# Serialising the GpSimd set-up instructions in a raw Bass multi-head attention kernel

A Trainium2 kernel in raw Bass, reviewed for correctness before it was run.

## The reference

~~~python
import numpy as np
import jax
import jax.numpy as jnp
def _softmax(x, axis=-1):
    return jax.nn.softmax(x, axis=axis)
def _gelu(x):
    return jax.nn.gelu(x, approximate=True)
def _silu(x):
    return jax.nn.silu(x)
def _sigmoid(x):
    return jax.nn.sigmoid(x)
def _layernorm(x, axis=-1, eps=1e-05):
    m = jnp.mean(x, axis=axis, keepdims=True)
    v = jnp.var(x, axis=axis, keepdims=True)
    return (x - m) / jnp.sqrt(v + eps)
def _scatter_add(tgt, idx, src, axis=0):
    return tgt.at[idx].add(src)
def _segment_sum(src, seg, n):
    return jax.ops.segment_sum(src, seg, n)
kernel_name = 'mk_rec_standalone_d1_rec_r8_6da5a6'
def setup_inputs(seed: int=0):
    np.random.seed(seed)
    _w = jnp.asarray
    def _rec_inputs():
        import jax
        import jax.numpy as jnp
        _rk = jax.random.key(seed)
        r_x = -0.000125008 + 0.999885 * jax.random.normal(jax.random.fold_in(_rk, 1), (512, 64, 128), jnp.float32)
        return r_x
    r_x = _rec_inputs()
    def _L0_rec_setup():
        import jax, jax.numpy as jnp
        import numpy as np
        B, N, D = (512, 64, 128)
        H, ATT = (8, 32)
        SCALE = ATT ** (-0.5)
        key = jax.random.key(seed)
        k1, k2, k3, k4, k5 = jax.random.split(key, 5)
        x = jax.random.normal(k1, (B, N, D), dtype=jnp.float32)
        W_Q = jax.random.normal(k2, (H, D, ATT), dtype=jnp.float32) * (2.0 / (D + ATT)) ** 0.5
        W_K = jax.random.normal(k3, (H, D, ATT), dtype=jnp.float32) * (2.0 / (D + ATT)) ** 0.5
        W_V = jax.random.normal(k4, (H, D, ATT), dtype=jnp.float32) * (2.0 / (D + ATT)) ** 0.5
        W_res = jax.random.normal(k5, (D, H * ATT), dtype=jnp.float32) * (2.0 / (D + H * ATT)) ** 0.5
        return {'x': x, 'W_Q': W_Q, 'W_K': W_K, 'W_V': W_V, 'W_res': W_res}
    _L0_rec_all = _L0_rec_setup()
    _L0_rec_in = {k: v for k, v in _L0_rec_all.items() if k in ('W_Q', 'W_K', 'W_V', 'W_res')}
    del _L0_rec_all
    return {'r_x': r_x, 'L0_rec_W_Q': _L0_rec_in['W_Q'], 'L0_rec_W_K': _L0_rec_in['W_K'], 'L0_rec_W_V': _L0_rec_in['W_V'], 'L0_rec_W_res': _L0_rec_in['W_res']}
def reference(r_x, L0_rec_W_Q, L0_rec_W_K, L0_rec_W_V, L0_rec_W_res):
    import jax
    import jax.numpy as jnp
    def _L0_rec_ref(x, W_Q, W_K, W_V, W_res):
        import jax, jax.numpy as jnp
        import numpy as np
        B, N, D = (512, 64, 128)
        H, ATT = (8, 32)
        SCALE = ATT ** (-0.5)
        Q = jnp.einsum('bnd,hdk->bhnk', x, W_Q)
        K = jnp.einsum('bnd,hdk->bhnk', x, W_K)
        V = jnp.einsum('bnd,hdk->bhnk', x, W_V)
        scores = jnp.einsum('bhnk,bhmk->bhnm', Q, K) * SCALE
        attn = jax.nn.softmax(scores, axis=-1)
        ctx = jnp.einsum('bhnm,bhmk->bhnk', attn, V)
        ctx = ctx.transpose(0, 2, 1, 3).reshape(x.shape[0], x.shape[1], H * ATT)
        res = x @ W_res
        return jax.nn.relu(ctx + res)
    y = _L0_rec_ref(r_x, L0_rec_W_Q, L0_rec_W_K, L0_rec_W_V, L0_rec_W_res)
    return y
_drawn_inputs = setup_inputs
def setup_inputs(seed=0):
    import zlib
    import numpy as np
    out = dict(_drawn_inputs(seed))
    spreads = {}
    factors = {}
    for name, (base, spread) in spreads.items():
        noise = np.random.default_rng([zlib.crc32(name.encode()), seed]).standard_normal(out[name].shape)
        drawn = base * np.exp(spread * noise) if base else spread * noise
        out[name] = jnp.asarray(drawn.astype(out[name].dtype))
    for name, factor in factors.items():
        out[name] = (out[name] * factor).astype(out[name].dtype)
    return out
~~~

## The kernel before

This version failed with a data race:

~~~text
RaceCondition: Serialization hazard (Pool instruction with Q7 core 2 writing SBUF partitions 32-47 then Pool instruction with Q7 core 0 writing SBUF partitions 32-47): the earlier instruction is Pool instruction #10 and engine Pool is only synchronized with Pool instructions through #8 when the current instruction issues; two Q7 cores both reading, or both writing, the same 16 SBUF partitions at the same time can corrupt data and hang the Pool engine (seen on trn2 hardware). Make the Pool engine wait for the earlier instruction's completion before it issues the current one.
Earlier instruction:
I-119 :  PL TensorScalarAffineSelect out=[dt.float32@identity_set:[[128, 128], [1, 128]]] in=[R[Pool_val_1065353216_120], dt.float32@identity_set:[[128, 128], [1, 128]]] base=0 pattern=[[-1, 128]] channel_multiplier=1 compare_op=AluOpType.not_equal fill_value=nan 
Current instruction:
I-123 :  PL Memset out=[dt.float32@parity_set+65:[[2, 32], [1, 1]]] mode=Const constant=1065353216 
~~~

~~~python
import concourse.bass as bass
from concourse import mybir
from contextlib import ExitStack
def build_attention_program(nc: bass.Bass, x_t: bass.AP, w_t: bass.AP, out: bass.AP):
    fp32 = mybir.dt.float32
    fp32r = mybir.dt.float32r
    ALU = mybir.AluOpType
    ACT = mybir.ActivationFunctionType
    AX = mybir.AxisListType
    D, TOKENS = x_t.shape
    F = out.shape[1]
    N, ATT = 64, 32
    H = F // ATT
    HP = H // 2
    SCALE = float(ATT) ** -0.5
    TILE = 128
    TB = TILE // N
    GT = 4
    GROUP = GT * TILE
    GROUPS = TOKENS // GROUP
    TILES = TOKENS // TILE
    CHUNKS = F // 128
    QK = 2 * CHUNKS
    PLAN = [[], [(1, 0)], [(1, 1), (0, 0)], [(0, 1)]]
    QK_BEFORE = [0, 0, 1, 3]
    IN_ORDER = [one for plan in PLAN for one in plan]
    BODY = 2 * GT
    TURNS = (TILES - 2) // BODY
    ctx = ExitStack()
    with ctx:
        def sb(name, shape, dt=fp32):
            return ctx.enter_context(nc.sbuf_tensor(name, shape, dt))
        def bank(name):
            return ctx.enter_context(nc.psum_tensor(name, [128, 512], fp32))
        def sem(name):
            return ctx.enter_context(nc.semaphore(name))
        w_in = sb("w_in", [128, 4 * F])
        w_hi = sb("w_hi", [128, 4 * F], fp32r)
        w_lo = sb("w_lo", [128, 4 * F], fp32r)
        x_in = [sb(f"x_in{p}", [128, GROUP]) for p in range(2)]
        x_hi = [sb(f"x_hi{p}", [128, GROUP], fp32r) for p in range(2)]
        x_lo = [sb(f"x_lo{p}", [128, GROUP], fp32r) for p in range(2)]
        qT = [sb(f"qT{p}", [128, CHUNKS, GROUP]) for p in range(2)]
        kT = [sb(f"kT{p}", [128, CHUNKS, 2, GROUP]) for p in range(2)]
        probs = [sb(f"probs{p}", [128, H, N]) for p in range(2)]
        row_max = [sb(f"row_max{p}", [128, H]) for p in range(2)]
        probs_t = sb("probs_t", [128, HP, TILE])
        v_blocks = [sb(f"v_blocks{p}", [128, TB, HP, 2, ATT + 1]) for p in range(2)]
        inv_sum = sb("inv_sum", [128, H])
        head_out = sb("head_out", [128, H, ATT])
        out_sb = [sb(f"out_sb{p}", [128, GT, F]) for p in range(2)]
        identity = sb("identity", [128, 128])
        parity = sb("parity", [128, 2])
        qk_bank = [bank(f"qk_bank{i}") for i in range(2)]
        score_bank = [bank(f"score_bank{i}") for i in range(2)]
        probs_t_bank = bank("probs_t_bank")
        v_bank = bank("v_bank")
        ctx_bank = bank("ctx_bank")
        res_bank = bank("res_bank")
        ctx_psum = ctx_bank[:, 0:H * (ATT + 1)].rearrange("p (h e) -> p h e", h=H)
        w_loaded = sem("w_loaded")
        x_loaded = [sem(f"x_loaded{p}") for p in range(2)]
        stored = [sem(f"stored{p}") for p in range(2)]
        zeroed = sem("zeroed")
        constants = sem("constants")
        w_rounded = sem("w_rounded")
        w_split = sem("w_split")
        x_rounded = sem("x_rounded")
        x_split = sem("x_split")
        qk_projected = sem("qk_projected")
        qk_copied = sem("qk_copied")
        scores_begun = sem("scores_begun")
        scored = sem("scored")
        maxed = sem("maxed")
        scores_shifted = sem("scores_shifted")
        exped = sem("exped")
        transposed = sem("transposed")
        probs_t_copied = sem("probs_t_copied")
        v_projected = sem("v_projected")
        v_copied = sem("v_copied")
        res_projected = sem("res_projected")
        attended = sem("attended")
        inverted = sem("inverted")
        scaled = sem("scaled")
        res_added = sem("res_added")
        finished = sem("finished")
        block = ctx.enter_context(nc.Block())
        def tile(turn, s):
            return turn * BODY + s
        def group(turn, s):
            return turn * (BODY // GT) + s // GT
        LAST = ((TILES - 1) // BODY, (TILES - 1) % BODY)
        def side(s):
            return (s // GT) % 2
        def reaches(count, least):
            return not isinstance(count, int) or count >= least
        def run_tiles(eng, step):
            step(0, 0)
            with eng.Fori(0, TURNS) as turn:
                for s in range(1, BODY + 1):
                    step(turn, s)
            for t in range(TURNS * BODY + 1, TILES):
                step(t // BODY, t % BODY)
        @block.sync
        def _(sp):
            def load(g, p):
                sp.dma_start(x_in[p][:, :], x_t[:, bass.ds(g * GROUP, GROUP)]).then_inc(x_loaded[p], 16)
            def store(g, p):
                sp.wait_ge(finished, g * GT + GT)
                rows = out[bass.ds(g * GROUP, GROUP), :].rearrange("(t p) f -> p t f", p=TILE)
                sp.dma_start(rows, out_sb[p][:, :, :]).then_inc(stored[p], 16)
            sp.dma_start(w_in[:, :], w_t).then_inc(w_loaded, 16)
            load(0, 0)
            load(1, 1)
            with sp.Fori(0, GROUPS // 2 - 1) as turn:
                for p in range(2):
                    sp.wait_ge(x_split, turn * 2 + (p + 1))
                    load(turn * 2 + (p + 2), p)
                    store(turn * 2 + p, p)
            for p in range(2):
                store(GROUPS - 2 + p, p)
            for p in range(2):
                sp.wait_ge(stored[p], 16 * (GROUPS // 2))
        @block.gpsimd
        def _(pool):
            nc.gpsimd.memset(identity[:, :], 0.0)
            nc.gpsimd.memset(parity[:, :], 0.0)
            for p in range(2):
                last = nc.gpsimd.memset(v_blocks[p][:, :, :, :, :], 0.0)
            last.then_inc(zeroed, 1)
            pool.wait_ge(zeroed, 1)
            nc.gpsimd.affine_select(out=identity[:, :], in_=identity[:, :], compare_op=ALU.not_equal, fill=1.0,
                                    base=0, pattern=[[-1, 128]], channel_multiplier=1)
            for q in range(4):
                nc.gpsimd.memset(parity[32 * q:32 * q + 32, q % 2:q % 2 + 1], 1.0)
            for p in range(2):
                for j in range(2):
                    last = nc.gpsimd.memset(v_blocks[p][64 * j:64 * j + 64, :, :, j, ATT:ATT + 1], 1.0)
            last.then_inc(constants, 1)
        @block.tensor
        def _(pe):
            def three_products(psum, w_cols, x_cols, p, x_stationary):
                for n, (w, x) in enumerate(((w_lo, x_hi[p]), (w_hi, x_lo[p]), (w_hi, x_hi[p]))):
                    stationary, moving = w[:, w_cols], x[:, x_cols]
                    if x_stationary:
                        stationary, moving = moving, stationary
                    last = nc.tensor.matmul(psum, stationary, moving, start=(n == 0), stop=(n == 2))
                return last
            def project_qk(turn, s, done, is_k, c):
                g = group(turn, s)
                pe.wait_ge(x_split, g + 1)
                if reaches(g, 1) or done >= 2:
                    pe.wait_ge(qk_copied, g * QK + (done - 1))
                col = is_k * F + c * 128
                three_products(qk_bank[done % 2][:, :], slice(col, col + 128), slice(0, GROUP),
                               side(s), False).then_inc(qk_projected, 1)
            def scores(turn, s):
                p, u, t = side(s), s % GT, tile(turn, s)
                if u == 0:
                    pe.wait_ge(qk_copied, group(turn, s) * QK + QK)
                if reaches(t, 2):
                    pe.wait_ge(scores_shifted, t - 1)
                pe.sem_inc(scores_begun, 1)
                for b in range(TB):
                    tok = slice(u * TILE + b * N, u * TILE + b * N + N)
                    for hp in range(HP):
                        rows = slice(64 * (hp % 2), 64 * (hp % 2) + 64)
                        last = nc.tensor.matmul(
                            score_bank[s % 2][64 * b:64 * b + 64, 128 * hp:128 * hp + 128],
                            qT[p][rows, hp // 2, tok], kT[p][rows, hp // 2, :, tok], start=True, stop=True)
                last.then_inc(scored, 1)
            def transposes(turn, s):
                pe.wait_ge(exped, tile(turn, s) + 1)
                for hp in range(HP):
                    last = nc.tensor.transpose(probs_t_bank[:, 128 * hp:128 * hp + 128],
                                               probs[s % 2][:, 2 * hp:2 * hp + 2, :].rearrange("p h m -> p (h m)"),
                                               identity[:, :])
                last.then_inc(transposed, 1)
            def project_v(turn, s):
                t, u = tile(turn, s), s % GT
                if reaches(t, 1):
                    pe.wait_ge(v_copied, t)
                three_products(v_bank[:, 0:F], slice(2 * F, 3 * F), slice(u * TILE, u * TILE + TILE),
                               side(s), True).then_inc(v_projected, 1)
            def project_res(turn, s):
                t, u = tile(turn, s), s % GT
                if reaches(t, 1):
                    pe.wait_ge(res_added, t)
                three_products(res_bank[:, 0:F], slice(3 * F, 4 * F), slice(u * TILE, u * TILE + TILE),
                               side(s), True).then_inc(res_projected, 1)
            def attend(turn, s):
                t = tile(turn, s)
                if reaches(t, 1):
                    pe.wait_ge(scaled, t)
                pe.wait_ge(v_copied, t + 1)
                pe.wait_ge(probs_t_copied, t + 1)
                for b in range(TB):
                    for hp in range(HP):
                        last = nc.tensor.matmul(
                            ctx_psum[64 * b:64 * b + 64, 2 * hp:2 * hp + 2, :],
                            probs_t[:, hp, 64 * b:64 * b + 64], v_blocks[s % 2][:, b, hp, :, :],
                            start=True, stop=True)
                last.then_inc(attended, 1)
            def step(turn, s):
                scores(turn, s)
                if not isinstance(turn, int) or group(turn, s) + 1 < GROUPS:
                    for n, (is_k, c) in enumerate(PLAN[s % GT]):
                        project_qk(turn, s + GT, QK_BEFORE[s % GT] + n, is_k, c)
                more = reaches(tile(turn, s), 1)
                if more:
                    transposes(turn, s - 1)
                project_v(turn, s)
                if more:
                    project_res(turn, s - 1)
                    attend(turn, s - 1)
            pe.wait_ge(constants, 1)
            pe.wait_ge(w_split, 1)
            for n, (is_k, c) in enumerate(IN_ORDER):
                project_qk(0, 0, n, is_k, c)
            run_tiles(pe, step)
            transposes(*LAST)
            project_res(*LAST)
            attend(*LAST)
        @block.scalar
        def _(act):
            def copy_qk(turn, s, done, is_k, c):
                g, p = group(turn, s), side(s)
                act.wait_ge(qk_projected, g * QK + (done + 1))
                if done == 0 and reaches(g, 2):
                    act.wait_ge(scored, g * GT - GT)
                if is_k:
                    for j in range(2):
                        last = nc.scalar.activation(kT[p][:, c, j, :], qk_bank[done % 2][:, :], ACT.Copy,
                                                    scale=parity[:, j:j + 1])
                else:
                    last = nc.scalar.activation(qT[p][:, c, :], qk_bank[done % 2][:, :], ACT.Copy)
                last.then_inc(qk_copied, 1)
            def copy_probs_t(turn, s):
                act.wait_ge(transposed, tile(turn, s) + 1)
                nc.scalar.activation(probs_t[:, :, :], probs_t_bank[:, :].rearrange("p (c n) -> p c n", c=HP),
                                     ACT.Copy).then_inc(probs_t_copied, 1)
            def copy_v(turn, s):
                t = tile(turn, s)
                act.wait_ge(v_projected, t + 1)
                if reaches(t, 2):
                    act.wait_ge(attended, t - 1)
                for b in range(TB):
                    v = v_bank[64 * b:64 * b + 64, 0:F].rearrange("p (c j k) -> p j c k", c=HP, j=2)
                    for j in range(2):
                        last = nc.scalar.activation(v_blocks[s % 2][64 * j:64 * j + 64, b, :, j, 0:ATT],
                                                    v[:, j, :, :], ACT.Copy)
                last.then_inc(v_copied, 1)
            def exp(turn, s):
                t = tile(turn, s)
                act.wait_ge(scores_shifted, t + 1)
                nc.scalar.activation(probs[s % 2][:, :, :], probs[s % 2][:, :, :], ACT.Exp,
                                     scale=SCALE).then_inc(exped, 1)
            def step(turn, s):
                todo = []
                if not isinstance(turn, int) or group(turn, s) + 1 < GROUPS:
                    todo = [(QK_BEFORE[s % GT] + n, is_k, c) for n, (is_k, c) in enumerate(PLAN[s % GT])]
                for what in todo:
                    if what[0] == QK - 1:
                        copy_qk(turn, s + GT, *what)
                if reaches(tile(turn, s), 1):
                    copy_probs_t(turn, s - 1)
                copy_v(turn, s)
                exp(turn, s)
                for what in todo:
                    if what[0] != QK - 1:
                        copy_qk(turn, s + GT, *what)
            act.wait_ge(constants, 1)
            for n, (is_k, c) in enumerate(IN_ORDER):
                copy_qk(0, 0, n, is_k, c)
            run_tiles(act, step)
            copy_probs_t(*LAST)
        @block.vector
        def _(dve):
            def split_x(turn, s):
                g, p = group(turn, s), side(s)
                dve.wait_ge(x_loaded[p], turn * 16 + (s // BODY) * 16 + 16)
                if reaches(g, 2):
                    dve.wait_ge(res_projected, g * GT - GT)
                nc.vector.tensor_copy(x_hi[p][:, :], x_in[p][:, :]).then_inc(x_rounded, 1)
                dve.wait_ge(x_rounded, g + 1)
                nc.vector.tensor_tensor(x_lo[p][:, :], x_in[p][:, :], x_hi[p][:, :].bitcast(fp32),
                                        ALU.subtract).then_inc(x_split, 1)
            def shift(turn, s):
                t = tile(turn, s)
                dve.wait_ge(scored, t + 1)
                sc = score_bank[s % 2][:, :].rearrange("p (h m) -> p h m", h=H)
                nc.vector.tensor_reduce(out=row_max[s % 2][:, :], in_=sc, axis=AX.X, op=ALU.max).then_inc(maxed, 1)
                dve.wait_ge(maxed, t + 1)
                if reaches(t, 2):
                    dve.wait_ge(transposed, t - 1)
                nc.vector.tensor_tensor(probs[s % 2][:, :, :], sc,
                                        row_max[s % 2][:, :].unsqueeze(2).to_broadcast([128, H, N]),
                                        ALU.subtract).then_inc(scores_shifted, 1)
            def finish(turn, s):
                t, p, u = tile(turn, s), side(s), s % GT
                dve.wait_ge(attended, t + 1)
                nc.vector.reciprocal(inv_sum[:, :], ctx_psum[:, :, ATT]).then_inc(inverted, 1)
                dve.wait_ge(inverted, t + 1)
                nc.vector.tensor_tensor(head_out[:, :, :], ctx_psum[:, :, 0:ATT],
                                        inv_sum[:, :].unsqueeze(2).to_broadcast([128, H, ATT]),
                                        ALU.mult).then_inc(scaled, 1)
                if u == 0 and reaches(t, 2 * GT):
                    dve.wait_ge(stored[p], turn * 16 + (s // BODY) * 16)
                dve.wait_ge(scaled, t + 1)
                dve.wait_ge(res_projected, t + 1)
                o = out_sb[p][:, u, :]
                nc.vector.tensor_tensor(o, res_bank[:, 0:F], head_out[:, :, :].rearrange("p h k -> p (h k)"),
                                        ALU.add).then_inc(res_added, 1)
                dve.wait_ge(res_added, t + 1)
                nc.vector.tensor_scalar(o, o, 0.0, None, ALU.max).then_inc(finished, 1)
            def step(turn, s):
                shift(turn, s)
                if s % GT == 0 and (not isinstance(turn, int) or group(turn, s) + 1 < GROUPS):
                    split_x(turn, s + GT)
                if reaches(tile(turn, s), 1):
                    finish(turn, s - 1)
            dve.wait_ge(w_loaded, 16)
            nc.vector.tensor_copy(w_hi[:, :], w_in[:, :]).then_inc(w_rounded, 1)
            dve.wait_ge(w_rounded, 1)
            nc.vector.tensor_tensor(w_lo[:, :], w_in[:, :], w_hi[:, :].bitcast(fp32),
                                    ALU.subtract).then_inc(w_split, 1)
            split_x(0, 0)
            run_tiles(dve, step)
            finish(*LAST)
def kernel(r_x, L0_rec_W_Q, L0_rec_W_K, L0_rec_W_V, L0_rec_W_res):
    import numpy as np
    import concourse.bacc as bacc
    from concourse.bass_utils import run_bass_kernel_spmd
    B, N, D = r_x.shape
    H, _, ATT = L0_rec_W_Q.shape
    F = H * ATT
    x_t = np.ascontiguousarray(np.asarray(r_x).reshape(B * N, D).transpose(1, 0))
    per_head = [np.asarray(w).transpose(1, 0, 2).reshape(D, F) for w in (L0_rec_W_Q, L0_rec_W_K, L0_rec_W_V)]
    w_t = np.ascontiguousarray(np.concatenate(per_head + [np.asarray(L0_rec_W_res)], axis=1))
    nc = bacc.Bacc("TRN2", target_bir_lowering=False, num_devices=1)
    x_dram = nc.dram_tensor("x_t", x_t.shape, mybir.dt.float32, kind="ExternalInput").ap()
    w_dram = nc.dram_tensor("w_t", w_t.shape, mybir.dt.float32, kind="ExternalInput").ap()
    out_dram = nc.dram_tensor("out", (B * N, F), mybir.dt.float32, kind="ExternalOutput").ap()
    build_attention_program(nc, x_dram, w_dram, out_dram)
    r = run_bass_kernel_spmd(nc, [{"x_t": x_t, "w_t": w_t}], core_ids=[0])
    return r.results[0]["out"].reshape(B, N, F)
~~~

## The change

The kernel computes eight-head attention plus a residual projection and ReLU over 512 batches of 64 tokens, with every engine programmed by hand and ordered by semaphores. This version makes the constant set-up on GpSimd strictly sequential. A helper, `in_turn`, attaches an increment of `pool_steps` to each instruction and makes the engine wait for it before issuing the next. The last memset signals `constants`, which releases TensorE and ScalarE.

~~~diff
--- before.py
+++ after.py
@@ -60,9 +60,9 @@
         ctx_psum = ctx_bank[:, 0:H * (ATT + 1)].rearrange("p (h e) -> p h e", h=H)
         w_loaded = sem("w_loaded")
         x_loaded = [sem(f"x_loaded{p}") for p in range(2)]
         stored = [sem(f"stored{p}") for p in range(2)]
-        zeroed = sem("zeroed")
+        pool_steps = sem("pool_steps")
         constants = sem("constants")
         w_rounded = sem("w_rounded")
         w_split = sem("w_split")
         x_rounded = sem("x_rounded")
@@ -122,21 +122,27 @@
             for p in range(2):
                 sp.wait_ge(stored[p], 16 * (GROUPS // 2))
         @block.gpsimd
         def _(pool):
-            nc.gpsimd.memset(identity[:, :], 0.0)
-            nc.gpsimd.memset(parity[:, :], 0.0)
+            count = 0
+            def in_turn(instruction):
+                nonlocal count
+                count += 1
+                instruction.then_inc(pool_steps, 1)
+                pool.wait_ge(pool_steps, count)
+            in_turn(nc.gpsimd.memset(identity[:, :], 0.0))
+            in_turn(nc.gpsimd.memset(parity[:, :], 0.0))
             for p in range(2):
-                last = nc.gpsimd.memset(v_blocks[p][:, :, :, :, :], 0.0)
-            last.then_inc(zeroed, 1)
-            pool.wait_ge(zeroed, 1)
-            nc.gpsimd.affine_select(out=identity[:, :], in_=identity[:, :], compare_op=ALU.not_equal, fill=1.0,
-                                    base=0, pattern=[[-1, 128]], channel_multiplier=1)
+                in_turn(nc.gpsimd.memset(v_blocks[p][:, :, :, :, :], 0.0))
+            in_turn(nc.gpsimd.affine_select(out=identity[:, :], in_=identity[:, :], compare_op=ALU.not_equal,
+                                            fill=1.0, base=0, pattern=[[-1, 128]], channel_multiplier=1))
             for q in range(4):
-                nc.gpsimd.memset(parity[32 * q:32 * q + 32, q % 2:q % 2 + 1], 1.0)
+                in_turn(nc.gpsimd.memset(parity[32 * q:32 * q + 32, q % 2:q % 2 + 1], 1.0))
             for p in range(2):
                 for j in range(2):
                     last = nc.gpsimd.memset(v_blocks[p][64 * j:64 * j + 64, :, :, j, ATT:ATT + 1], 1.0)
+                    if (p, j) != (1, 1):
+                        in_turn(last)
             last.then_inc(constants, 1)
         @block.tensor
         def _(pe):
             def three_products(psum, w_cols, x_cols, p, x_stationary):
~~~

## The check

The check is the build for the chip, then a run in the instruction-level simulator with its race detector on. The run must end, and the outputs must be finite and agree with the reference within bounds. The ways it can end:

A. it passes
B. a data race: two accesses to the same memory (SBUF, PSUM or DRAM) that nothing orders, a PSUM bank conflict among them
C. a semaphore race: a wait that different increments can meet, or an increment or clear that is not ordered with a wait and can change what the wait sees
D. deadlock or hang: instructions wait on each other for ever, whether the build finds the cycle, the simulator stops, or the run times out
E. NaN or inf turns up in an output or on the way
F. wrong values: finite, but they differ from the reference by more than the check allows
G. a read of memory that was never written or still holds another tile's data, or an access out of bounds
H. the build refuses the kernel: no space, an operand or instruction that the hardware rules do not allow, or a check of the builder such as low-precision accumulation
I. the chip stops the program with an error

## The review, before the run

**GpSimd set-up (the changed area).** `in_turn` covers the identity memset (1), parity (2), both `v_blocks` (3, 4), `affine_select` (5), four parity bands (6–9) and three ones-columns (10–12). The thirteenth instruction is excluded by `(p, j) != (1, 1)` and carries `constants` instead. Each wait equals the count just incremented, and only Pool increments `pool_steps`. No two Pool instructions overlap, so differing core-to-partition assignments cannot meet. When `constants` is 1, Pool has already waited for everything earlier. Both `pe.wait_ge(constants, 1)` and `act.wait_ge(constants, 1)` are met. No reference to `zeroed` remains.

**Trip counts.** TILES=256, BODY=8 and TURNS=31. One step, then 31×8, then tiles 249–255, makes 256. Group 63 is split at turn 30, s=8. It is projected in the tail steps (31,1..3), and steps (31,4..7) skip. On turn 0, symbolic waits such as `t - 1` at s=1 evaluate to 0, never negative.

**Inputs.** `x_loaded[p]` waits for 16·(g//2+1). The reload waits for `x_split`, so one load per buffer is in flight. `split_x` reuses `x_hi`/`x_lo` after `res_projected >= 4g-4`, the last reader of group g-2. TensorE issues that reader after the group's QK and V products.

**QK banks.** `qk_copied >= g*QK + (done - 1)` gives the count after the previous user of `qk_bank[done % 2]`: 4g-1 for done=0 and 4g+2 for done=3. `qT`/`kT` reuse waits for `scored >= 4g-4`.

**Scores and probabilities.** `score_bank[s % 2]` is rewritten after `scores_shifted >= t-1`. `probs` is rewritten after `transposed >= t-1`. `probs_t_bank` has no direct wait, but `exped >= t+1` comes from an ACT instruction issued after `copy_probs_t(t-1)`. The single `probs_t` is protected because `transposed(t)` follows `attend(t-1)` in TensorE order.

**V, context, residual.** `v_copied >= t`, `attended >= t-1`, `scaled >= t` and `res_added >= t` each name the last reader of the buffer being rewritten. VectorE waits on `maxed`, `inverted`, `scaled` and `res_added` for its own dependent pairs.

**Output.** `stored[p] >= 16*(g//2)` at u=0 protects `out_sb`. A store waits for `finished >= 4g+4`. SP ends at 16·32=512 per side.

**Deadlock.** PE step t needs ACT and DVE work from step t-1, or step-t work whose PE input was issued earlier in the same step. For example, `attend(t-1)` needs `copy_probs_t(t-1)`. At t%4=3 that follows the done=3 copy, already projected in PE step t. SP loads two groups ahead. No cycle is found.

**Layout and initialisation.** Parity masks alternate 32-row bands, so `kT[..., j, ...]` keeps one head of each pair. `v_blocks` is block diagonal, and its ones column yields the softmax sum. All 128×512 score elements and 264 context columns are written before being read. SBUF use is under 80 KiB per partition, and exactly eight banks are taken.

**Numerics.** The max is subtracted before Exp with positive SCALE, so sums are at least 1. The three fp32r products drop only lo·lo.

**`scores_begun`.** It is incremented once per tile and never waited on, so it is harmless.

**Least trusted place.** In `scores`, hp=0 and hp=1 use rows 0–63 and 64–127 but write the same bank and partitions `64 * b`. The Trainium skill's "PSUM — Partial Sum Buffer" page says different row tiles writing one bank and quadrant at once collide on the chip. Nothing in the code separates these matmuls. The columns are disjoint, each is a closed `start=True, stop=True` group, and TensorE completes matmuls in order. An address-and-order race detector should therefore accept them, while one that models row-tile concurrency would report a bank conflict. The earlier failure stopped in set-up, so it offers no evidence either way.

Chances: A 70%, B 17%, C 2%, D 3%, E 1%, F 3%, G 1%, H 2%, I 1%.

Forecast: A

## The result

The version failed with a data race.

~~~text
PsumBankConflict: PSUM bank conflict (core 0): PE WRITE(score_bank0) and the earlier PE WRITE(score_bank0) both use PSUM bank 2, partitions 0-31, and nothing orders them: the earlier instruction is PE instruction #13 and engine PE is only synchronized with PE instructions through #12. PSUM collision: two Tensor Engine matmuls from different row tiles (stationary operands at SBUF partitions 0 and 64, tiling mode 64x64) write the same PSUM bank quadrant (partitions 0-63 and 0-63) without ordering. The PE array runs different row tiles of one tiling mode concurrently; on trn2 this is NRT error 1004 (PSUM_COLLISION) at 4 or more fp32 columns per matmul and silently wrong sums at 1-2 columns. Order the two with a semaphore wait, or put them on different banks. (neuron-cc's scheduler fences such pairs, in a pass concourse does not run; Tile serializes the accesses to each PSUM bank.)
Prior Instruction I-165 :  PE Matmult out=[dt.float32@score_bank0_set:[[512, 64], [1, 128]]] in=[dt.float32@kT0_set:[[2048, 64], [512, 2], [1, 64]], dt.float32@qT0_set:[[1024, 64], [1, 64]]] start_tensor_calc=True stop_tensor_calc=True tile_size=(64, 64) tile_position=(0, 0) 
Current Instruction I-166 :  PE Matmult out=[dt.float32@score_bank0_set+128:[[512, 64], [1, 128]]] in=[dt.float32@kT0_set+131072:[[2048, 64], [512, 2], [1, 64]], dt.float32@qT0_set+65536:[[1024, 64], [1, 64]]] start_tensor_calc=True stop_tensor_calc=True tile_size=(64, 64) tile_position=(64, 0) 
~~~

## The repair

A later version passed the same check. Against the failing version:

~~~diff
--- before.py
+++ after.py
@@ -42,8 +42,8 @@
         x_lo = [sb(f"x_lo{p}", [128, GROUP], fp32r) for p in range(2)]
         qT = [sb(f"qT{p}", [128, CHUNKS, GROUP]) for p in range(2)]
         kT = [sb(f"kT{p}", [128, CHUNKS, 2, GROUP]) for p in range(2)]
-        probs = [sb(f"probs{p}", [128, H, N]) for p in range(2)]
-        row_max = [sb(f"row_max{p}", [128, H]) for p in range(2)]
+        probs = [sb(f"probs{p}", [128, 2, H // 2, N]) for p in range(2)]
+        row_max = [sb(f"row_max{p}", [128, 2, H // 2]) for p in range(2)]
         probs_t = sb("probs_t", [128, HP, TILE])
         v_blocks = [sb(f"v_blocks{p}", [128, TB, HP, 2, ATT + 1]) for p in range(2)]
         inv_sum = sb("inv_sum", [128, H])
@@ -52,7 +52,8 @@
         identity = sb("identity", [128, 128])
         parity = sb("parity", [128, 2])
         qk_bank = [bank(f"qk_bank{i}") for i in range(2)]
-        score_bank = [bank(f"score_bank{i}") for i in range(2)]
+        score_banks = ctx.enter_context(nc.psum_tensor("score_banks", [128, 2, 512], fp32))
+        score = score_banks[:, :, 0:H // 2 * N].rearrange("p r (q m) -> p r q m", m=N)
         probs_t_bank = bank("probs_t_bank")
         v_bank = bank("v_bank")
         ctx_bank = bank("ctx_bank")
@@ -164,22 +165,23 @@
                 p, u, t = side(s), s % GT, tile(turn, s)
                 if u == 0:
                     pe.wait_ge(qk_copied, group(turn, s) * QK + QK)
-                if reaches(t, 2):
-                    pe.wait_ge(scores_shifted, t - 1)
+                if reaches(t, 1):
+                    pe.wait_ge(scores_shifted, t)
                 pe.sem_inc(scores_begun, 1)
-                for b in range(TB):
-                    tok = slice(u * TILE + b * N, u * TILE + b * N + N)
-                    for hp in range(HP):
-                        rows = slice(64 * (hp % 2), 64 * (hp % 2) + 64)
-                        last = nc.tensor.matmul(
-                            score_bank[s % 2][64 * b:64 * b + 64, 128 * hp:128 * hp + 128],
-                            qT[p][rows, hp // 2, tok], kT[p][rows, hp // 2, :, tok], start=True, stop=True)
+                for c in range(CHUNKS):
+                    for b in range(TB):
+                        tok = slice(u * TILE + b * N, u * TILE + b * N + N)
+                        for r in range(2):
+                            rows = slice(64 * r, 64 * r + 64)
+                            last = nc.tensor.matmul(
+                                score[64 * b:64 * b + 64, r, 2 * c:2 * c + 2, :],
+                                qT[p][rows, c, tok], kT[p][rows, c, :, tok], start=True, stop=True)
                 last.then_inc(scored, 1)
             def transposes(turn, s):
                 pe.wait_ge(exped, tile(turn, s) + 1)
                 for hp in range(HP):
                     last = nc.tensor.transpose(probs_t_bank[:, 128 * hp:128 * hp + 128],
-                                               probs[s % 2][:, 2 * hp:2 * hp + 2, :].rearrange("p h m -> p (h m)"),
+                                               probs[s % 2][:, hp % 2, hp // 2 * 2:hp // 2 * 2 + 2, :].rearrange("p j m -> p (j m)"),
                                                identity[:, :])
                 last.then_inc(transposed, 1)
             def project_v(turn, s):
@@ -259,7 +261,7 @@
             def exp(turn, s):
                 t = tile(turn, s)
                 act.wait_ge(scores_shifted, t + 1)
-                nc.scalar.activation(probs[s % 2][:, :, :], probs[s % 2][:, :, :], ACT.Exp,
+                nc.scalar.activation(probs[s % 2][:, :, :, :], probs[s % 2][:, :, :, :], ACT.Exp,
                                      scale=SCALE).then_inc(exped, 1)
             def step(turn, s):
                 todo = []
@@ -294,13 +296,13 @@
             def shift(turn, s):
                 t = tile(turn, s)
                 dve.wait_ge(scored, t + 1)
-                sc = score_bank[s % 2][:, :].rearrange("p (h m) -> p h m", h=H)
-                nc.vector.tensor_reduce(out=row_max[s % 2][:, :], in_=sc, axis=AX.X, op=ALU.max).then_inc(maxed, 1)
+                most = row_max[s % 2][:, :, :]
+                nc.vector.tensor_reduce(out=most, in_=score, axis=AX.X, op=ALU.max).then_inc(maxed, 1)
                 dve.wait_ge(maxed, t + 1)
                 if reaches(t, 2):
                     dve.wait_ge(transposed, t - 1)
-                nc.vector.tensor_tensor(probs[s % 2][:, :, :], sc,
-                                        row_max[s % 2][:, :].unsqueeze(2).to_broadcast([128, H, N]),
+                nc.vector.tensor_tensor(probs[s % 2][:, :, :, :], score,
+                                        most.unsqueeze(3).to_broadcast([128, 2, H // 2, N]),
                                         ALU.subtract).then_inc(scores_shifted, 1)
             def finish(turn, s):
                 t, p, u = tile(turn, s), side(s), s % GT
~~~

## Which parts matter

Each of these was run through the same check:

- only the part of the repair at lines 45 to 46 (from `probs = [sb(f"probs{p}", [128, H, N]) for p in range(2)]`) of the failing version: was refused by the build ("ValueError: Input dims and shape must have the same length. input_dims = [["p"], ["h"], ["m"]], input_shape = [128, 2, 4, 64] /   line 226, in _: run_tiles(pe, step) /   line 101, in run_tiles: step(turn, s)")
- only the part of the repair at lines 182 to 182 (from `probs[s % 2][:, 2 * hp:2 * hp + 2, :].rearrange("p h m -> p (h m)"),`) of the failing version: was refused by the build ("IndexError: too many indices for AP: access pattern is 3-dimensional, but 4 were indexed /   line 226, in _: run_tiles(pe, step) /   line 101, in run_tiles: step(turn, s)")
- only the part of the repair at lines 262 to 262 (from `nc.scalar.activation(probs[s % 2][:, :, :], probs[s % 2][:, :, :], ACT`) of the failing version: was refused by the build ("IndexError: too many indices for AP: access pattern is 3-dimensional, but 4 were indexed /   line 281, in _: run_tiles(act, step) /   line 98, in run_tiles: step(0, 0)")
- the repair without its part at lines 45 to 46 (from `probs = [sb(f"probs{p}", [128, H, N]) for p in range(2)]`) of the failing version: was refused by the build ("IndexError: too many indices for AP: access pattern is 3-dimensional, but 4 were indexed /   line 228, in _: run_tiles(pe, step) /   line 102, in run_tiles: step(turn, s)")
- the repair without its part at lines 182 to 182 (from `probs[s % 2][:, 2 * hp:2 * hp + 2, :].rearrange("p h m -> p (h m)"),`) of the failing version: was refused by the build ("ValueError: Input dims and shape must have the same length. input_dims = [["p"], ["h"], ["m"]], input_shape = [128, 2, 4, 64] /   line 228, in _: run_tiles(pe, step) /   line 102, in run_tiles: step(turn, s)")
- the repair without its part at lines 262 to 262 (from `nc.scalar.activation(probs[s % 2][:, :, :], probs[s % 2][:, :, :], ACT`) of the failing version: passed the check

## Why

The fault is in `scores`, which the change under review did not touch. Its inner loop takes `rows = slice(64 * (hp % 2), 64 * (hp % 2) + 64)`. Both operands therefore start at SBUF partition 0 for even `hp` and at partition 64 for odd `hp`, which places the matmuls on two different row tiles of the array.

The output, `score_bank[s % 2][64 * b:64 * b + 64, 128 * hp:128 * hp + 128]`, selects its bank from `s` and its partitions from `b`. Neither depends on `hp % 2`, so both row tiles write the same bank and the same quadrants. Only the columns differ.

The message's offsets identify the pair:
- The prior matmul has all offsets at zero, so it is b=0, hp=0 at the start of a group.
- The current one writes at +128, which is hp=1.
- Its `kT0_set+131072` is 131072 / 2048 = 64 partitions down. Its `qT0_set+65536` is 65536 / 1024 = 64 partitions down.
- The tile positions are (0, 0) and (64, 0), and both outputs lie on partitions 0-63 of bank 2.

The four opening `project_qk` calls issue 4 × 3 = 12 matmuls. If the message's PE numbers count matmuls from one, #13 is the first scores matmul, in `step(0, 0)`. Program order on PE does not order the pair, because row tiles run concurrently and no wait stands between them. The same clash recurs at every change of `hp` within one `b`; the run shows only the first.

The `in_turn` serialisation did its own job. PE waits for `constants` before any matmul, so the set-up had finished without complaint when PE reached this point. The row-tile clash was already in the earlier version, which stopped before reaching it.

The repair replaces the two alternating banks with `score_banks`, a `[128, 2, 512]` PSUM tensor. Its middle index r is one 2 KiB bank, and the matmul writes `score[64 * b:64 * b + 64, r, 2 * c:2 * c + 2, :]` from `slice(64 * r, 64 * r + 64)`. Row tile r now writes only bank r. Matmuls with different `b` still share a bank but use different quadrants. The shared resource is gone, so this is a cure.

The other edits follow from it:
- Every tile now uses both banks, so the old two-tile spacing no longer protects them. `pe.wait_ge(scores_shifted, t)` makes tile t wait until VectorE has read tile t-1. The new banks without this wait were not run.
- Head order in PSUM becomes (r, c, j) instead of (c, r, j). `probs`, `row_max`, the `shift` views and the transposes' slice `hp % 2, hp // 2 * 2:hp // 2 * 2 + 2` carry that order and restore `hp` = 2c + r in `probs_t`.

The runs of parts show that the `probs`/`row_max` declarations and the transposes' slice are tied by shape: each alone, or the repair without either, was refused by the build. They support the cure and are not themselves the ordering fix. The edit in `exp` is unnecessary, since the repair without it passed. The declaration of `score_banks`, the wait, the loop and the `shift` lines were not run separately.

The runs do not settle whether the new nesting order c, b, r matters. Nor do they show whether keeping the old banks and adding a semaphore wait at each row-tile change would pass, as the message suggests (not run).

## On a chip

Yes, it would do harm: each of these matmuls writes 128 fp32 columns, and the Trainium skill's page "PSUM — Partial Sum Buffer" records that two TensorE writes from different row tiles of one tiling mode into one bank and quadrant raise error 1004 at four or more columns. The tool message states the same, and no chip run of this kernel is shown.

## The review in hindsight

The review found the right place and named the cause, but chose A and gave B 17%. It said that hp=0 and hp=1 "write the same bank and partitions `64 * b`", cited the collision rule, and added that "Nothing in the code separates these matmuls."

The step that went wrong is the weight put on "An address-and-order race detector should therefore accept them" over its own alternative, a detector that "models row-tile concurrency". Nothing supported taking the check's detector for the first kind, which compares addresses and trusts PE order, and the check lists PSUM bank conflicts among data races. The three reasons given do not meet the rule. Disjoint columns do not help, because the rule is per bank and quadrant. Closed `start=True, stop=True` groups concern accumulation, not concurrent writes. In-order completion does not prevent overlap: the Trainium skill's "TensorE: Matmul & The Clock Gate" page shows matmuls on different row tiles starting about 4 ns apart.

Reading `rows` beside the output slice was enough to see it: the row tile changes with `hp % 2`, the bank and partitions do not, and the width of 128 is far above four columns.

Its account of the Pool set-up was right, and so was its remark that the earlier failure "offers no evidence either way" about later code.

## What to carry to other kernels

When matmuls contract over fewer than 128 partitions, write down for each its row tile (start partition of the operands), its output bank and its output quadrants. Two different row tiles of one tiling mode that write one bank and quadrant with no wait or explicit drain between them conflict, even with disjoint columns and in program order, so check that such row tiles write different banks or quadrants or that a semaphore wait or an explicit drain orders the writes. If that takes banks away from double buffering, recount the wait that guards their reuse. When a change clears a fault early in a program, review the unchanged code after it as if it had never run.
